# A change to a kernel

A Trainium2 kernel in raw Bass. Each change is traced through the code before it is run; then its result is given, and at the end why.

## The kernel

This version passes the check below. Parts that the changes do not touch are left out, as marked.

~~~python
from contextlib import ExitStack
import numpy as np
import concourse.bass as bass
from concourse import mybir
ALU = mybir.AluOpType
ACT = mybir.ActivationFunctionType
F32 = mybir.dt.float32
F32R = mybir.dt.float32r
BF16 = mybir.dt.bfloat16
I32 = mybir.dt.int32
AX_X = mybir.AxisListType.X
P = 128
BANK = 512
SLAB = 256
EPS = 1e-5
# ... lines 16 to 18 left out
        self.nc, self.at, self.end = nc, start, end
    def tile(self, name, shape, dtype=F32):
        size = {F32: 4, F32R: 4, I32: 4, BF16: 2}[dtype]
        for n in shape[1:]:
            size *= n
        t = self.nc.alloc_sbuf_tensor_at(name, list(shape), dtype, offset=self.at)
        self.at += (size + 31) // 32 * 32
        assert self.at <= self.end, (name, self.at, self.end)
        return t
# ... lines 28 to 32 left out
):
    TOK, DM = x.shape
    DI = conv_b.shape[0]
    NS = A_log.shape[1]
    R = W_dt.shape[0]
    HD = Wq.shape[1]
    DH = P
    NH = HD // DH
    INTER = gate_idx_T.shape[1]
    NLUT = lut.shape[0]
    NT = TOK // P
    KD = DM // P
    CT = DI // P
    NB = TOK // BANK
# ... lines 47 to 51 left out
    MW = [min(P, INTER - m * P) for m in range(FM)]
    with ExitStack() as ctx:
        sem = lambda name: ctx.enter_context(nc.semaphore(name))
        psum = ctx.enter_context(nc.psum_tensor("psum", [P, 8, BANK], F32))
        base = (nc.sbuf_base + 31) // 32 * 32
# ... lines 57 to 63 stand in the diff
        half_neg = keep.tile("half_neg", [P, NT])
        ones_col = keep.tile("ones_col", [P, 1])
        stats = keep.tile("stats", [P, NT, 6])
# ... lines 67 to 72 stand in the diff
        convb_half = keep.tile("convb_half", [P, CT])
        bdt = keep.tile("bdt", [P, CT])
        dskip = keep.tile("dskip", [P, CT])
        alog = keep.tile("alog", [P, CT, NS])
        aneg = keep.tile("aneg", [P, CT, NS])
        carry = keep.tile("carry", [P, CT, NS])
        bq_t = keep.tile("bq_t", [P, NH])
        bk_t = keep.tile("bk_t", [P, NH])
        bv_t = keep.tile("bv_t", [P, NH])
        bo_row = keep.tile("bo_row", [P, DM])
        res = keep.tile("res", [P, NT, DM])
        xn_at = keep.at
        xn = keep.tile("xn", [P, NT, DM])
        xnT_at = keep.at
        xnT = keep.pair("xnT", [P, KD, TOK])
        def cursor(at, end=top):
            return SbufPlan(nc, at, end)
        mp = cursor(keep.at)
        wx = mp.pair("wx", [P, CT, R + 2 * NS])
        wdt = mp.pair("wdt", [P, DI])
        wout = mp.pair("wout", [P, CT, DM])
# ... lines 94 to 96 left out
        inner = (inner_hi_t, mp.tile("inner_lo", [P, CT, TOK], F32R))
        rp = cursor(raws, mp.at)
        wx_raw = rp.tile("wx_raw", [P, CT, R + 2 * NS])
        wdt_raw = rp.tile("wdt_raw", [P, DI])
        wout_raw = rp.tile("wout_raw", [P, CT, DM])
# ... lines 102 to 128 stand in the diff
        sz2 = cursor(shared).tile("sz2", [P, CT, TOK])
        assert pre.at <= top - 4 * P
        dtin = cursor(xn_at).pair("dtin", [P, 1, TOK])
        softp = taps
        HALF = TOK // 2
        dt = cursor(xnT_at, keep.at).tile("dt", [P, CT, TOK])
        sp = cursor(rings_at, rings_end)
        rows = [sp.tile(f"rows{i}", [P, 2, HALF]) for i in range(3)]
# ... lines 137 to 175 left out
        probs = [ap_.tile(f"probs{i}", [P, TOK]) for i in range(2)]
        qstage = [qstage0, cursor(late).tile("qstage1", [P, HH, NH, HTOK])]
        pT.append(cursor(top - 2 * 4 * NT * SLAB).pair("pT1", [P, NT, SLAB]))
        q_raw = [xn[:, i * NT // 2:(i + 1) * NT // 2].rearrange("p t c -> p (t c)").rearrange(
# ... lines 180 to 189 stand in the diff
        carried = sem("carried")
# ... lines 191 to 196 stand in the diff
        consts_cast = sem("consts_cast")
        out_stored = sem("out_stored")
        spilled = [sem(f"spilled{i}") for i in range(3)]
        dve_own = sem("dve_own")
        act_own = sem("act_own")
        pool_own = sem("pool_own")
        ln_stats, ln_mv, ln_rstd, ln_xn, ln_turned, ln_hi, ln_lo = (
# ... lines 204 to 211 stand in the diff
         softp_done, relu_done, dt_done, dtu_done, decay_done, drive_done, scanned,
         weighed, y_added, y_read, inner_f, inner_hi, inner_a_lo, inner_b_lo, op_made, res1) = (
            sem(n) for n in (
                "xz_made", "tap_mid", "conv_done", "tanh_done", "gated", "xc_hi", "xc_lo", "xd_made", "xd_hi",
                "xd_lo", "dtp_made", "softp_done", "relu_done", "dt_done", "dtu_done", "decay_done", "drive_done", "scanned", "weighed", "y_added", "y_read", "inner_f", "inner_hi",
# ... lines 217 to 228 left out
        def product(e, acc, pairs, first=True, last=True):
            n = len(pairs)
            for i, ((wh, wl), (mh, ml)) in enumerate(pairs):
                e.matmul(acc, wh, mh, start=first and i == 0, stop=False)
                e.matmul(acc, wh, ml, start=False, stop=False)
                mm = e.matmul(acc, wl, mh, start=False, stop=last and i == n - 1)
            return mm
        def cut(pair, *ix):
            return tuple(t[ix] for t in pair)
        def split_hi_pool(e, hi, src):
            return e.tensor_scalar(hi, src, 1.0, 0.0, ALU.mult, ALU.add)
        def split_lo(e, lo, src, hi):
            return e.tensor_tensor(lo, src, f32(hi), ALU.subtract)
        builds = []
# ... lines 243 to 249 left out
        NBUILD = len(builds)
        row_groups = lambda b: (builds[b][3] + RG - 1) // RG
        idx_loads = lambda b: KG * (1 if builds[b][3] % RG == 0 else 2)
        idx_upto = lambda b: 16 * sum(idx_loads(a) for a in range(b % 2, b + 1, 2))
# ... lines 254 to 268 stand in the diff
            s, c = divmod(j, CT)
# ... lines 270 to 291 left out
        def all_spilled(e):
            for i in range(3):
                e.wait_ge(spilled[i], 32 * ((NBUILD + 2 - i) // 3))
# ... lines 295 to 380 left out
        def load_w(e, n):
# ... lines 382 to 384 left out
            cols = slice(r * 2 * DH, (r + 1) * 2 * DH)
            src = Wo[cols, :] if name == "wo" else (Wk if name == "wk" else Wv)[:, cols]
            e.dma_start(w_raw[:], src.rearrange("(k p) n -> p k n", p=P)).then_inc(ld["w"], 16)
        def load_rows(e, s):
            if s >= 3:
                e.wait_ge(drive_done, CT * (s - 2))
# ... lines 391 to 399 stand in the diff
                wait_cast(e, b - 2)
            whole = parts // RG
            for k in range(KG):
                at = slice(k * RG, (k + 1) * RG)
                e.dma_start(idx_t[b % 2][at, 0:whole * cols].rearrange("r (j c) -> r j c", c=cols),
                            src[0:whole * RG].rearrange("(j r) c -> r j c", r=RG)).then_inc(ld[f"idx{b % 2}"], 16)
                if parts > whole * RG:
                    e.dma_start(idx_t[b % 2][k * RG:k * RG + parts - whole * RG, whole * cols:(whole + 1) * cols],
                                src[whole * RG:parts]).then_inc(ld[f"idx{b % 2}"], 16)
        def spill(e, b):
            dram, where, _, parts, cols = builds[b]
            e.wait_ge(weight_lo, b + 1)
            for i, t in enumerate(built[b % 3]):
                e.dma_start(dram[i][where], f32(t[0:parts, 0:cols])).then_inc(spilled[b % 3], 16)
        @block.sync
# ... lines 415 to 455 stand in the diff
            load_wq(e, 1)
# ... lines 457 to 478 left out
        def turn_normed(e, L, g):
# ... lines 480 to 482 left out
            for t in range(2):
                for k in range(KD):
                    mm = e.transpose(psum[:, turn_bank(L, g), (2 * t + k) * P:(2 * t + k + 1) * P],
                                     xn[:, 2 * g + t, k * P:(k + 1) * P], ident[:])
            mm.then_inc(ln_turned, 1)
        def made_weight(e, b):
            _, _, _, parts, cols = builds[b]
            e.wait_ge(masks_made, KK * (b + 1))
            if b == 0:
                e.wait_ge(lut_made, 1)
            if b >= 2:
                e.wait_ge(weight_lo, b - 1)
            else:
                e.wait_ge(ln_lo, 3 + b)
            for k in range(KK):
                for l in range(3):
                    for j in range(row_groups(b)):
                        mm = e.matmul(psum[j * RG:(j + 1) * RG, 6 + b % 2, 0:cols], lutw[:, l * KK + k],
                                      masks[b % 2][k][:, j * cols:(j + 1) * cols],
# ... lines 502 to 508 stand in the diff
                    e.wait_ge(win_z_lo if m else win_x_lo, 1)
# ... lines 510 to 548 stand in the diff
            made = lambda b: made_weight(e, b)
            xz(0)
            xz(1)
            made(0)
            xz(2)
            made(1)
# ... lines 555 to 576 stand in the diff
            e.wait_ge(relu_done, CT)
            e.wait_ge(softp_done, CT)
            for j in sum_order:
# ... lines 580 to 589 left out
                    turn_normed(e, 1, 0)
# ... lines 591 to 597 stand in the diff
                e.wait_ge(mw_lo, 3)
# ... lines 599 to 773 left out
        def turned_high(e, L, g):
            e.wait_ge(ln_turned, 4 * L + g + 1)
            src, dst = turn_views(L, g)
            nc.scalar.activation(dst[0], src, ACT.Copy).then_inc(ln_hi, 1)
        def act_layer_norm(e, L):
# ... lines 779 to 791 stand in the diff
                    e.wait_ge(gated, m - 1)
                if m < CT:
                    e.wait_ge(conv_done, m + 1)
# ... lines 795 to 810 stand in the diff
                    e.wait_ge(gated, 2 * CT)
                e.wait_ge(dtp_made, c + 1)
                if c >= 2:
                    e.wait_ge(dt_done, c - 1)
                t = softp[c % 2]
                nc.scalar.activation(t[:], two(dt_slot(c)), ACT.Abs, bias=bdt[:, c:c + 1]).then_inc(act_own, 1)
                e.wait_ge(act_own, 2 * c + 1)
# ... lines 818 to 826 stand in the diff
                if b >= 3:
                    e.wait_ge(spilled[b % 3], 32 * (b // 3))
                nc.scalar.activation(built[b % 3][0][0:parts, 0:cols], psum[0:parts, 6 + b % 2, 0:cols],
# ... lines 830 to 879 stand in the diff
                if j >= 2:
                    e.wait_ge(scanned, j - 1)
                nc.scalar.activation(decay[j % 2], dt[:, c, half * HALF:(half + 1) * HALF], ACT.Exp,
                                     scale=aneg[:, c, s % NS:s % NS + 1]).then_inc(decay_done, 1)
            def carry_state(j):
                s, c = divmod(j, CT)
                e.wait_ge(scanned, j + 1)
                nc.scalar.activation(carry[:, c, s:s + 1], state[j % 4][:, HALF - 1:HALF],
                                     ACT.Copy).then_inc(carried, 1)
# ... lines 889 to 895 stand in the diff
                    e.wait_ge(weighed, dve_upto_step[CT * s - 1])
# ... lines 897 to 902 stand in the diff
                if 1 <= j <= CT * NS:
# ... lines 904 to 1012 left out
        def value_views(s):
            h, g = divmod(s, NT // 2)
            dst = [t[:, h % 2, g * SLAB:(g + 1) * SLAB] for t in oT[h // 2 % 2]]
# ... lines 1016 to 1029 stand in the diff
            nc.scalar.activation(wdt[0][:], wdt_raw[:], ACT.Copy).then_inc(mw_hi, 1)
            e.wait_ge(ld["wout"], 16)
            nc.scalar.activation(wout[0][:], wout_raw[:], ACT.Copy).then_inc(mw_hi, 1)
# ... lines 1033 to 1038 left out
        def ln_statistics(e, L, g, ready):
            for i in (2 * g, 2 * g + 1):
                e.wait_ge(*ready(i))
                nc.vector.bn_stats(stats[:, i], res[:, i]).then_inc(ln_stats, 1)
            for i in (2 * g, 2 * g + 1):
                e.wait_ge(ln_stats, NT * L + i + 1)
                nc.vector.bn_aggr(mean_var[:, i], stats[:, i]).then_inc(ln_mv, 1)
# ... lines 1046 to 1050 left out
        def dve_layer_norm(e, L, ready, residual=lambda i: None):
            for g in range(NT // 2 + 2):
                if g < NT // 2:
                    residual(2 * g)
                    residual(2 * g + 1)
                    ln_statistics(e, L, g, ready)
                if 1 <= g <= NT // 2:
                    ln_normalise(e, L, g - 1)
                if g >= 2:
                    turned_low(e, L, g - 2)
        def turned_low(e, L, g):
            e.wait_ge(ln_hi, 4 * L + g + 1)
            src, dst = turn_views(L, g)
            nc.vector.tensor_tensor(dst[1], src, f32(dst[0]), ALU.subtract).then_inc(ln_lo, 1)
        def dve_masks(e, b):
            wait_cast(e, b)
            if b >= 2:
                e.wait_ge(weight_made, b - 1)
# ... lines 1069 to 1084 stand in the diff
                own[0] += 1
                e.wait_ge(dve_own, own[0])
                if l < 2:
                    nc.vector.tensor_tensor(lut_rest[l][:], rest[:], limbs[:, l], ALU.subtract).then_inc(dve_own, 1)
                    own[0] += 1
                    rest = lut_rest[l]
                    e.wait_ge(dve_own, own[0])
            n = 3 * KK
            nc.vector.tensor_tensor(
                lutw[:], same_row[:].rearrange("p (o r) -> p o r", o=1).broadcast_to([P, n, RG]),
# ... lines 1095 to 1122 stand in the diff
                e.wait_ge(act_own, 2 * c + 1)
                nc.vector.tensor_scalar(dt[:, c], two(dt_slot(c)), bdt[:, c:c + 1], 0.0,
                                        ALU.add, ALU.max).then_inc(relu_done, 1)
            def add_parts(c):
                e.wait_ge(softp_done, c + 1)
# ... lines 1128 to 1134 stand in the diff
            conv(1)
            gate(0)
            conv(2)
# ... lines 1138 to 1185 stand in the diff
                e.wait_ge(drive_done, j + 1)
# ... lines 1187 to 1207 left out
            def skip(c, half):
                cols = slice(half * HALF, (half + 1) * HALF)
# ... lines 1210 to 1212 left out
                nc.vector.scalar_tensor_tensor(out=dtu[:, c, cols], in0=xc[:, c, cols], scalar=dskip[:, c:c + 1],
                                               in1=psum[:, c], op0=ALU.mult, op1=ALU.add).then_inc(y_read, 1)
            def silu_gate(c, half):
                cols = slice(half * HALF, (half + 1) * HALF)
# ... lines 1217 to 1223 stand in the diff
            for j in range(steps + 1):
# ... lines 1225 to 1230 stand in the diff
                    dt_times_x(c, 1)
# ... lines 1232 to 1254 left out
        own = [0]
# ... lines 1256 to 1313 left out
        def dve_attention(e):
# ... lines 1315 to 1370 left out
            for n in range(NH * NT):
# ... lines 1372 to 1380 left out
                if n < NT:
                    nc.vector.tensor_tensor(res[:, n], res[:, n], bo_row[:], ALU.add).then_inc(bo_added, 1)
            value_lo(NH * NT - 1)
            dve_layer_norm(e, 3, lambda i: (unit_done, unit_no[("O", NP - 1, i // 2)] + 1),
                           lambda i: None if i % 2 else unit(("O", NP - 1, i // 2)))
        @block.vector
        def _(e):
# ... lines 1388 to 1406 stand in the diff
            dve_ffn(e, 1)
        def pool_rstd(e, L, g):
            two = slice(2 * g, 2 * g + 2)
            e.wait_ge(ln_mv, NT * L + 2 * g + 2)
# ... lines 1411 to 1415 left out
        def pool_layer_norm(e, L):
            e.wait_ge(consts_made, 3)
            for g in range(NT // 2):
                pool_rstd(e, L, g)
        pown = [0]
# ... lines 1421 to 1489 left out
        def _(e):
            nc.gpsimd.memset(ident[:], 0.0).then_inc(pool_own, 1)
            nc.gpsimd.memset(causal[:], 0.0).then_inc(pool_own, 1)
            nc.gpsimd.memset(half_neg[:], -0.5).then_inc(consts_made, 1)
            e.wait_ge(pool_own, 2)
            pown[0] += 2
            nc.gpsimd.affine_select(out=ident[:], in_=ident[:], compare_op=ALU.not_equal, fill=1.0, base=0,
# ... lines 1497 to 1507 stand in the diff
                pool_lo(e, w[1][:], raw[:], w[0][:], mw_lo)
            def xc_low(m):
                if m == 0:
# ... lines 1511 to 1526 stand in the diff
                cols = slice(half * HALF, (half + 1) * HALF)
# ... lines 1528 to 1533 stand in the diff
                    e.wait_ge(y_added, sum_place[pool_steps[n - 2]] + 1)
                nc.gpsimd.tensor_tensor(pool_weighted[n % 2], state[j % 4], c_row[j // CT % 3],
                                        ALU.mult).then_inc(pool_weighed, 1)
            for j in range(2 * CT * NS):
                s, c = divmod(j, CT)
                half = s // NS
# ... lines 1540 to 1586 left out
~~~

## The check

Each version is built for the chip and then run in the instruction-level simulator with its race detector on. The run must end, and the outputs must be finite and agree with the reference within bounds. A version can fail by a data race, a semaphore race, a deadlock, NaN or inf, wrong values, a read of memory that it has not written, or a refusal by the build. The simulator fills memory that was never written with NaN and refuses most reads of bytes that still belong to an earlier tile.

## Change 1, to the kernel above

~~~diff
--- before.py
+++ after.py
@@ -57,7 +57,6 @@
         top = nc.sbuf_usable_end // 32 * 32
         keep = SbufPlan(nc, base, top)
         ident = keep.tile("ident", [P, P])
-        ident_r = keep.tile("ident_r", [P, P], F32R)
         ident_b = keep.tile("ident_b", [P, P], BF16)
         causal = SbufPlan(nc, top - 4 * P, top).tile("causal", [P, P])
         causal_b = keep.tile("causal_b", [P, P], BF16)
@@ -67,6 +66,8 @@
         mean_var = keep.tile("mean_var", [P, NT, 2])
         var_eps = keep.tile("var_eps", [P, NT])
         rstd = keep.tile("rstd", [P, NT])
+        neg_mean = keep.tile("neg_mean", [P, NT])
+        shift = keep.tile("shift", [P, NT])
         convw = keep.tile("convw", [P, CT, 3])
         convw_half = keep.tile("convw_half", [P, CT, 3])
         convb = keep.tile("convb", [P, CT])
@@ -102,27 +103,32 @@
         building = mp.at
         dtu = mp.tile("dtu", [P, CT, TOK])
         rings_at = mp.at
-        mp.at += 9 * 4 * TOK
+        mp.at += 9 * 4 * TOK + 128
         rings_end = mp.at
-        bp = cursor(building, mp.at)
+        bp = cursor(building, rings_at)
         BW = INTER // 2
         KG, RG = 4, 32
         KK = NLUT // KG
-        idx_t = [bp.tile(f"idx{i}", [P, KG * BW], I32) for i in range(2)]
-        idx_b = [bp.tile(f"idx_b{i}", [P, KG * BW], BF16) for i in range(2)]
-        masks = [[bp.tile(f"mask{k}_{i}", [P, KG * BW], BF16) for k in range(KK)] for i in range(2)]
+        halves = [bp, cursor(rings_at + 12 * TOK, rings_at + 28 * TOK)]
+        masks = [[halves[i].tile(f"mask{k}_{i}", [P, KG * BW], BF16) for k in range(KK)] for i in range(2)]
+        idx_b = [halves[i].tile(f"idx_b{i}", [P, KG * BW], BF16) for i in range(2)]
+        lut_row = bp.tile("lut_row", [P, NLUT])
         lut_sel = bp.tile("lut_sel", [P, KK])
         lut_rest = [bp.tile(f"lut_rest{i}", [P, KK]) for i in range(2)]
         limbs = bp.tile("limbs", [P, 3, KK], BF16)
         group = bp.tile("group", [P, 1])
         same_row = bp.tile("same_row", [P, RG])
         lutw = bp.tile("lutw", [P, 3 * KK, RG], BF16)
-        bp = cursor(mp.at - 3 * 2 * 4 * BW, mp.at)
+        bp = cursor(rings_at, rings_at + 12 * TOK)
+        idx_t = [bp.tile(f"idx{i}", [P, KG * BW], I32) for i in range(2)]
+        bp = cursor(rings_at + 28 * TOK, rings_end)
         built = [bp.pair(f"built{i}", [P, BW]) for i in range(3)]
-        bc = mp.tile("bc", [2 * NS, TOK])
+        TQ = TOK // 4
+        bc = mp.tile("bc", [P, TQ])
         shared = mp.at
         pre = cursor(shared)
         win_raw = pre.tile("win_raw", [P, KD, 2 * DI])
+        pre.at += 8 * TOK
         win = pre.pair("win", [P, KD, 2 * DI])
         taps = [pre.tile(f"taps{i}", [P, TOK]) for i in range(2)]
         tanh_xz = [pre.tile(f"tanh_xz{i}", [P, TOK]) for i in range(2)]
@@ -180,10 +186,10 @@
             "p (c t) -> p c t", c=NH) for i in range(2)]
         wgu_dram = [nc.dram_tensor(f"wgu_dram{i}", [P, KD, 2 * INTER], F32, kind="Internal").ap() for i in range(2)]
         wdn_dram = [nc.dram_tensor(f"wdn_dram{i}", [P, FM, DM], F32, kind="Internal").ap() for i in range(2)]
-        bc_dram = nc.dram_tensor("bc_dram", [2 * NS, TOK], F32, kind="Internal").ap()
+        bc_dram = nc.dram_tensor("bc_dram", [4, 2, NS, TQ], F32, kind="Internal").ap()
         q_dram = nc.dram_tensor("q_dram", [NH, P, NH * HTOK], F32, kind="Internal").ap()
         ld = {n: sem("ld_" + n) for n in (
-            "x0", "x1", "x2", "x3", "win", "small", "scan", "lut", "bias", "wx", "wdt", "wout", "idx0", "idx1",
+            "x0", "x1", "x2", "x3", "win", "winz", "small", "scan", "lut", "bias", "wx", "wdt", "wout", "idx0", "idx1",
             "wgu", "wdn", "w", "wq0", "wq1", "q0", "q1", "rows0", "rows1", "rows2")}
         bc_copied, bc_stored, c_ready, pool_weighed = (
             sem(n) for n in ("bc_copied", "bc_stored", "c_ready", "pool_weighed"))
@@ -191,6 +197,7 @@
         q_start_stored, q_half_stored, q_end_stored = (
             sem(n) for n in ("q_start_stored", "q_half_stored", "q_end_stored"))
         wq_hi = sem("wq_hi")
+        ln_shift = sem("ln_shift")
         consts_made = sem("consts_made")
         ones_made = sem("ones_made")
         group_made = sem("group_made")
@@ -204,8 +211,8 @@
             sem(n) for n in ("ln_stats", "ln_mv", "ln_rstd", "ln_xn", "ln_turned", "ln_hi", "ln_lo"))
         win_hi, win_x_lo, win_z_lo = sem("win_hi"), sem("win_x_lo"), sem("win_z_lo")
         mw_hi, mw_lo = sem("mw_hi"), sem("mw_lo")
-        lut_made, act_cast, pool_cast, masks_made, weight_made, weight_hi, weight_lo = (
-            sem(n) for n in ("lut_made", "act_cast", "pool_cast", "masks_made", "weight_made", "weight_hi",
+        lut_made, idx_cast, masks_made, weight_made, weight_hi, weight_lo = (
+            sem(n) for n in ("lut_made", "idx_cast", "masks_made", "weight_made", "weight_hi",
                              "weight_lo"))
         small_done = sem("small_done")
         (xz_made, tap_mid, conv_done, tanh_done, gated, xc_hi, xc_lo, xd_made, xd_hi, xd_lo, dtp_made,
@@ -254,15 +261,16 @@
         def wide(t, b):
             return t[:, 0:row_groups(b) * builds[b][4]]
         def wait_cast(e, b):
-            if b % 2:
-                e.wait_ge(pool_cast, b // 2 + 1)
-            else:
-                e.wait_ge(act_cast, b // 2 + 1)
+            e.wait_ge(idx_cast, b + 1)
         def wait_cast_inputs(e, b):
             e.wait_ge(ld[f"idx{b % 2}"], idx_upto(b))
             if b >= 2:
                 e.wait_ge(masks_made, KK * (b - 1))
-        dt_slot = lambda c: 2 * CT + 1 + c + c // 2
+        slot = lambda n: 2 * (n % 3)
+        xz_slot = lambda m: slot(m) if m < 2 * CT - 1 else slot(2)
+        X_SLOT, BC_BANK = slot(1), slot(2)
+        dt_slot = lambda c: slot(c % 2)
+        two = lambda at: psum[:, at:at + 2].rearrange("p a b -> p (a b)")
         STEPS = 2 * CT * NS
         LAG = 3
         def pool_weighs(j):
@@ -391,9 +399,11 @@
                 e.wait_ge(c_ready, s - 2)
                 e.wait_ge(pool_weighed, pool_upto_step[CT * (s - 2) - 1])
             half, n = divmod(s, NS)
-            src = bc_dram.rearrange("(w n) t -> w n t", w=2)[:, n, half * HALF:(half + 1) * HALF]
-            e.dma_start(rows[s % 3][:], src.rearrange("(o w) t -> o w t", o=1).broadcast_to(
-                [P, 2, HALF])).then_inc(ld[f"rows{s % 3}"], 16)
+            for w in range(2):
+                src = bc_dram[2 * half:2 * half + 2, w, n]
+                e.dma_start(rows[s % 3][:, w].rearrange("p (j t) -> p j t", j=2),
+                            src.rearrange("(o j) t -> o j t", o=1).broadcast_to(
+                                [P, 2, TQ])).then_inc(ld[f"rows{s % 3}"], 16)
         def load_indices(e, b):
             _, _, src, parts, cols = builds[b]
             if b >= 2:
@@ -415,41 +425,47 @@
         def _(e):
             for g in range(NT // 2):
                 e.dma_start(res[:, 2 * g:2 * g + 2], x_t[:, 2 * g:2 * g + 2]).then_inc(ld[f"x{g}"], 16)
-            e.dma_start(win_raw[:], W_in.rearrange("(k p) n -> p k n", p=P)).then_inc(ld["win"], 16)
+            win_in = W_in.rearrange("(k p) n -> p k n", p=P)
+            e.dma_start(win_raw[:, :, 0:DI], win_in[:, :, 0:DI]).then_inc(ld["win"], 16)
             load_indices(e, 0)
-            load_indices(e, 1)
+            e.dma_start(lut_row[:], lut.rearrange("(o n) -> o n", o=1).broadcast_to([P, NLUT])).then_inc(ld["lut"], 16)
+            e.dma_start(win_raw[:, :, DI:2 * DI], win_in[:, :, DI:2 * DI]).then_inc(ld["winz"], 16)
             with nc.allow_non_contiguous_dma(reason="small vectors"):
                 e.dma_start(convw[:], conv_w.rearrange("(c p) o k -> p c (o k)", p=P)).then_inc(ld["small"], 16)
                 e.dma_start(convb[:], conv_b.rearrange("(c p) -> p c", p=P)).then_inc(ld["small"], 16)
+                load_indices(e, 1)
                 e.dma_start(wx_raw[:], W_x.rearrange("(c p) n -> p c n", p=P)).then_inc(ld["wx"], 16)
                 e.dma_start(wdt_raw[:], W_dt).then_inc(ld["wdt"], 16)
-                e.dma_start(wout_raw[:], W_out.rearrange("(c p) n -> p c n", p=P)).then_inc(ld["wout"], 16)
                 load_indices(e, 2)
-                load_indices(e, 3)
                 for t, v in ((bdt, b_dt), (dskip, D)):
                     e.dma_start(t[:], v.rearrange("(c p) -> p c", p=P)).then_inc(ld["scan"], 16)
                 e.dma_start(alog[:], A_log.rearrange("(c p) s -> p c s", p=P)).then_inc(ld["scan"], 16)
-            for b in range(4, NBUILD + 3):
-                if b < NBUILD:
-                    load_indices(e, b)
+                load_indices(e, 3)
+                e.dma_start(wout_raw[:], W_out.rearrange("(c p) n -> p c n", p=P)).then_inc(ld["wout"], 16)
+            for b in range(4, NBUILD):
+                load_indices(e, b)
+                if b == 2 * CT + 1:
+                    e.wait_ge(bc_copied, 1)
+                    for j in range(4):
+                        e.dma_start(bc_dram[j].rearrange("w n t -> (w n) t"),
+                                    bc[j * 2 * NS:(j + 1) * 2 * NS]).then_inc(bc_stored, 16)
                 spill(e, b - 4)
-                if b == 2 * CT + 3:
-                    e.wait_ge(bc_copied, 1)
-                    e.dma_start(bc_dram, bc[:]).then_inc(bc_stored, 16)
-            spill(e, NBUILD - 1)
-            e.wait_ge(weight_made, NBUILD)
-            e.wait_ge(bc_stored, 16)
+            e.wait_ge(idx_cast, NBUILD)
+            e.wait_ge(bc_stored, 64)
             for s in range(3):
                 load_rows(e, s)
+            for b in range(NBUILD - 4, NBUILD):
+                spill(e, b)
             e.wait_ge(dt_done, CT)
             all_spilled(e)
             load_ffn_weights(e, 0)
-            with nc.allow_non_contiguous_dma(reason="small vectors"):
-                for t, v in ((bq_t, bq), (bk_t, bk), (bv_t, bv)):
-                    e.dma_start(t[:], v.rearrange("(c p) -> p c", p=P)).then_inc(ld["bias"], 16)
-                e.dma_start(bo_row[:], bo.rearrange("(o n) -> o n", o=1).broadcast_to([P, DM])).then_inc(ld["bias"], 16)
             for s in range(3, 2 * NS):
                 load_rows(e, s)
+                if s == NS:
+                    with nc.allow_non_contiguous_dma(reason="small vectors"):
+                        for t, v in ((bq_t, bq), (bk_t, bk), (bv_t, bv)):
+                            e.dma_start(t[:], v.rearrange("(c p) -> p c", p=P)).then_inc(ld["bias"], 16)
+                    e.dma_start(bo_row[:], bo.rearrange("(o n) -> o n", o=1).broadcast_to([P, DM])).then_inc(ld["bias"], 16)
             e.wait_ge(op_made, NT)
             load_wq(e, 0)
             load_w(e, 0)
@@ -502,7 +518,6 @@
                                       start=k == 0 and l == 0, stop=k == KK - 1 and l == 2)
             mm.then_inc(weight_made, 1)
         def pe_mamba(e):
-            slot = lambda n: 2 * (n % 3)
             def xz(m):
                 if m in (0, CT):
                     e.wait_ge(win_hi, 1 + m // CT)
@@ -510,39 +525,42 @@
                 if 3 <= m < 3 + CT:
                     e.wait_ge(conv_done, m - 2)
                 if m >= 3 + CT:
-                    e.wait_ge(gated, m - 2)
+                    e.wait_ge(gated, CT + 2)
                 for n in range(NB):
                     if m == 0:
                         e.wait_ge(ln_lo, 2 * n + 2)
-                    mm = product(e, psum[:, slot(m) + n], [
+                    mm = product(e, psum[:, xz_slot(m) + n], [
                         (cut(win, slice(None), k, slice(m * P, (m + 1) * P)),
                          cut(xnT, slice(None), k, slice(n * BANK, (n + 1) * BANK))) for k in range(KD)])
                 mm.then_inc(xz_made, 1)
-            def x_dbl(m):
-                a, b, at = ((0, R, 2 * CT), (R, R + 2 * NS, 2 * CT + 3))[m]
-                if m == 0:
-                    e.wait_ge(mw_hi, 2)
-                    e.wait_ge(mw_lo, 2)
-                    e.wait_ge(gated, 2 * CT - 2)
-                    e.wait_ge(xc_lo, CT)
-                else:
-                    e.wait_ge(xd_lo, 1)
+            def x_dbl_step():
+                e.wait_ge(mw_hi, 2)
+                e.wait_ge(mw_lo, 2)
+                e.wait_ge(gated, CT + 1)
+                e.wait_ge(xc_lo, CT)
                 for n in range(NB):
-                    mm = product(e, psum[0:b - a, slot(at) + n], [
-                        (cut(wx, slice(None), c, slice(a, b)),
+                    mm = product(e, psum[:, X_SLOT + n], [
+                        (cut(wx, slice(None), c, slice(0, R)),
                          cut(inner, slice(None), c, slice(n * BANK, (n + 1) * BANK))) for c in range(CT)])
+                mm.then_inc(xd_made, 1)
+            def x_dbl_rows():
+                e.wait_ge(gated, 2 * CT)
+                for c in range(CT):
+                    for i, (w, x) in enumerate(((0, 0), (0, 1), (1, 0))):
+                        for j in range(4):
+                            mm = e.matmul(psum[j * 2 * NS:(j + 1) * 2 * NS, BC_BANK, 0:TQ], wx[w][:, c, R:R + 2 * NS],
+                                          inner[x][:, c, j * TQ:(j + 1) * TQ], start=c == 0 and i == 0,
+                                          stop=c == CT - 1 and i == 2)
                 mm.then_inc(xd_made, 1)
             def dt_raw(c):
                 if c == 0:
+                    e.wait_ge(gated, 2 * CT - 1)
                     e.wait_ge(xd_lo, 1)
-                    e.wait_ge(gated, 2 * CT - 1)
-                elif c == 1:
-                    e.wait_ge(gated, 2 * CT)
-                else:
+                if c >= 2:
                     e.wait_ge(relu_done, c - 1)
                     e.wait_ge(softp_done, c - 1)
                 for n in range(NB):
-                    mm = product(e, psum[:, slot(dt_slot(c)) + n], [
+                    mm = product(e, psum[:, dt_slot(c) + n], [
                         (cut(wdt, slice(None), slice(c * P, (c + 1) * P)),
                          dtin_cut(n))])
                 mm.then_inc(dtp_made, 1)
@@ -555,22 +573,22 @@
             xz(3)
             xz(4)
             xz(5)
+            xz(6)
+            x_dbl_step()
             made(2)
-            xz(6)
+            xz(7)
             made(3)
-            xz(7)
-            x_dbl(0)
+            dt_raw(0)
+            dt_raw(1)
+            x_dbl_rows()
             made(4)
             made(5)
-            dt_raw(0)
-            dt_raw(1)
+            dt_raw(2)
             made(6)
-            x_dbl(1)
+            dt_raw(3)
             made(7)
             made(8)
-            dt_raw(2)
             made(9)
-            dt_raw(3)
             for b in range(10, NBUILD):
                 made(b)
             e.wait_ge(consts_cast, 2)
@@ -591,7 +609,7 @@
                 if c == CT - 2 and s == NS + 11:
                     turn_normed(e, 1, 1)
         def wait_rows(e, s):
-            e.wait_ge(ld[f"rows{s % 3}"], 16 * (s // 3 + 1))
+            e.wait_ge(ld[f"rows{s % 3}"], 32 * (s // 3 + 1))
         def way_out(e, i):
             if i == 0:
                 e.wait_ge(mw_hi, 3)
@@ -779,13 +797,11 @@
             for g in range(NT // 2):
                 turned_high(e, L, g)
         def act_mamba(e):
-            slot = lambda n: 2 * (n % 3)
-            two = lambda n: psum[:, slot(n):slot(n) + 2].rearrange("p a b -> p (a b)")
             def tap(m):
                 e.wait_ge(xz_made, m + 1)
                 if m >= 2:
                     e.wait_ge(gated, m - 1)
-                nc.scalar.activation(taps[m % 2][:], two(m), ACT.Identity, bias=convb_half[:, m:m + 1],
+                nc.scalar.activation(taps[m % 2][:], two(xz_slot(m)), ACT.Identity, bias=convb_half[:, m:m + 1],
                                      scale=convw_half[:, m, 1:2]).then_inc(tap_mid, 1)
             def tanh(m):
                 if m >= 2:
@@ -795,16 +811,16 @@
                     nc.scalar.activation(tanh_xz[m % 2][:], taps[m % 2][:], ACT.Tanh).then_inc(tanh_done, 1)
                 else:
                     e.wait_ge(xz_made, m + 1)
-                    nc.scalar.activation(tanh_xz[m % 2][:], two(m), ACT.Tanh, scale=0.5).then_inc(tanh_done, 1)
+                    nc.scalar.activation(tanh_xz[m % 2][:], two(xz_slot(m)), ACT.Tanh, scale=0.5).then_inc(tanh_done, 1)
             def xc_high(m):
                 e.wait_ge(gated, m + 1)
                 nc.scalar.activation(inner[0][:, m], xc[:, m], ACT.Copy).then_inc(xc_hi, 1)
             def x_dbl_high(m):
                 e.wait_ge(xd_made, m + 1)
                 if m == 0:
-                    nc.scalar.activation(dtin[0][:, 0, 0:TOK], two(2 * CT), ACT.Copy).then_inc(xd_hi, 1)
+                    nc.scalar.activation(dtin[0][:, 0, 0:TOK], two(X_SLOT), ACT.Copy).then_inc(xd_hi, 1)
                 else:
-                    nc.scalar.activation(bc[:], two(2 * CT + 3)[0:2 * NS], ACT.Copy).then_inc(bc_copied, 1)
+                    nc.scalar.activation(bc[:], psum[:, BC_BANK, 0:TQ], ACT.Copy).then_inc(bc_copied, 1)
             def softplus_part(c):
                 if c == 0:
                     e.wait_ge(ld["scan"], 48)
@@ -818,9 +834,6 @@
                 nc.scalar.activation(t[:], t[:], ACT.Exp, scale=-1.0).then_inc(act_own, 1)
                 e.wait_ge(act_own, 2 * c + 2)
                 nc.scalar.activation(t[:], t[:], ACT.Ln, bias=ones_col[:]).then_inc(softp_done, 1)
-            def cast(b):
-                wait_cast_inputs(e, b)
-                nc.scalar.activation(wide(idx_b[b % 2], b), wide(idx_t[b % 2], b), ACT.Copy).then_inc(act_cast, 1)
             def high(b):
                 _, _, _, parts, cols = builds[b]
                 e.wait_ge(weight_made, b + 1)
@@ -830,50 +843,39 @@
                                      ACT.Copy).then_inc(weight_hi, 1)
             e.wait_ge(small_done, 1)
             e.wait_ge(ones_made, 1)
-            cast(0)
             tap(0)
             tap(1)
             tanh(0)
-            cast(2)
             tap(2)
             tanh(1)
             xc_high(0)
             tap(3)
             tanh(2)
+            xc_high(1)
             high(0)
-            xc_high(1)
             tanh(3)
+            xc_high(2)
             high(1)
-            xc_high(2)
             tanh(4)
             xc_high(3)
             tanh(5)
-            cast(4)
+            tanh(6)
+            x_dbl_high(0)
             high(2)
-            tanh(6)
+            tanh(7)
+            nc.scalar.preload_act_table_set("natural_log_exp_and_others")
+            softplus_part(0)
             high(3)
-            tanh(7)
-            cast(6)
-            x_dbl_high(0)
-            nc.scalar.preload_act_table_set("natural_log_exp_and_others")
-            high(4)
-            cast(8)
-            high(5)
-            softplus_part(0)
-            high(6)
             x_dbl_high(1)
             softplus_part(1)
-            high(7)
-            cast(10)
-            high(8)
+            high(4)
+            high(5)
             softplus_part(2)
-            high(9)
-            cast(12)
+            high(6)
             softplus_part(3)
-            for b in range(10, NBUILD):
+            nc.scalar.activation(aneg[:], alog[:], ACT.Exp).then_inc(act_own, 1)
+            for b in range(7, NBUILD):
                 high(b)
-            e.wait_ge(ld["scan"], 48)
-            nc.scalar.activation(aneg[:], alog[:], ACT.Exp).then_inc(act_own, 1)
             def decay_of(j):
                 s, c = divmod(j, CT)
                 half = s // NS
@@ -889,7 +891,6 @@
             e.wait_ge(relu_done, CT)
             e.wait_ge(dt_done, CT)
             e.wait_ge(small_done, 2)
-            e.wait_ge(weight_lo, NBUILD)
             def c_copy(s):
                 wait_rows(e, s)
                 if s:
@@ -897,6 +898,7 @@
                 nc.scalar.activation(c_psum, c_row[s % 3], ACT.Copy).then_inc(c_ready, 1)
             decay_of(0)
             decay_of(1)
+            e.wait_ge(weight_lo, NBUILD)
             c_copy(0)
             for j in range(2 * CT * NS):
                 s, c = divmod(j, CT)
@@ -1016,14 +1018,24 @@
             return dst, psum[:, job_bank(s), 0:SLAB]
         @block.scalar
         def _(e):
-            with nc.allow_non_contiguous_dma(reason="small vectors"):
-                table = lut.rearrange("(o n k) -> o n k", o=1, k=KG)
-                for k in range(KG):
-                    e.dma_start(lut_sel[k * RG:(k + 1) * RG], table[:, :, k].broadcast_to([RG, KK])).then_inc(ld["lut"], 16)
-            e.wait_ge(ld["win"], 16)
-            for cols in (slice(0, DI), slice(DI, 2 * DI)):
+            def normalise(g):
+                for i in (2 * g, 2 * g + 1):
+                    e.wait_ge(ln_shift, g + 1)
+                    nc.scalar.activation(xn[:, i], res[:, i], ACT.Identity, bias=shift[:, i:i + 1],
+                                         scale=rstd[:, i:i + 1]).then_inc(ln_xn, 1)
+            def win_high(name, cols):
+                e.wait_ge(ld[name], 16)
                 nc.scalar.activation(win[0][:, :, cols], win_raw[:, :, cols], ACT.Copy).then_inc(win_hi, 1)
-            act_layer_norm(e, 0)
+            normalise(0)
+            normalise(1)
+            turned_high(e, 0, 0)
+            win_high("win", slice(0, DI))
+            normalise(2)
+            turned_high(e, 0, 1)
+            normalise(3)
+            turned_high(e, 0, 2)
+            turned_high(e, 0, 3)
+            win_high("winz", slice(DI, 2 * DI))
             e.wait_ge(ld["wx"], 16)
             nc.scalar.activation(wx[0][:], wx_raw[:], ACT.Copy).then_inc(mw_hi, 1)
             e.wait_ge(ld["wdt"], 16)
@@ -1069,16 +1081,16 @@
             for k in range(KK):
                 nc.vector.tensor_scalar(wide(masks[b % 2][k], b), wide(idx_b[b % 2], b), float(KG * k), group[:, 0:1],
                                         ALU.subtract, ALU.is_equal).then_inc(masks_made, 1)
-        def dve_weight_low(e, b):
-            _, _, _, parts, cols = builds[b]
-            hi, lo = (t[0:parts, 0:cols] for t in built[b % 3])
-            e.wait_ge(weight_hi, b + 1)
-            nc.vector.tensor_tensor(lo, psum[0:parts, 6 + b % 2, 0:cols], f32(hi), ALU.subtract).then_inc(weight_lo, 1)
         def dve_lut(e):
             nc.vector.tensor_reduce(same_row[:], ident[:].rearrange("p (k r) -> p r k", r=RG), AX_X,
                                     ALU.add).then_inc(dve_own, 1)
             own[0] += 1
-            e.wait_ge(ld["lut"], 16 * KG)
+            e.wait_ge(ld["lut"], 16)
+            for k in range(KG):
+                at = slice(k * RG, (k + 1) * RG)
+                nc.vector.tensor_copy(lut_sel[at], lut_row[at].rearrange("p (a b) -> p a b", b=KG)[:, :, k]).then_inc(dve_own, 1)
+                own[0] += 1
+            e.wait_ge(dve_own, own[0])
             rest = lut_sel
             for l in range(3):
                 nc.vector.tensor_copy(limbs[:, l], rest[:]).then_inc(dve_own, 1)
@@ -1095,28 +1107,27 @@
                 limbs[:].rearrange("p l (k o) -> p (l k) o", o=1).broadcast_to([P, n, RG]),
                 ALU.mult).then_inc(lut_made, 1)
         def dve_mamba(e):
-            slot = lambda n: 2 * (n % 3)
-            two = lambda n: psum[:, slot(n):slot(n) + 2].rearrange("p a b -> p (a b)")
             def conv(m):
                 t = taps[m % 2]
                 e.wait_ge(tap_mid, m + 1)
-                nc.vector.scalar_tensor_tensor(out=t[:, 1:TOK], in0=two(m)[:, 0:TOK - 1], scalar=convw_half[:, m, 0:1],
+                nc.vector.scalar_tensor_tensor(out=t[:, 1:TOK], in0=two(xz_slot(m))[:, 0:TOK - 1], scalar=convw_half[:, m, 0:1],
                                                in1=t[:, 1:TOK], op0=ALU.mult, op1=ALU.add).then_inc(dve_own, 1)
                 own[0] += 1
                 e.wait_ge(dve_own, own[0])
-                nc.vector.scalar_tensor_tensor(out=t[:, 0:TOK - 1], in0=two(m)[:, 1:TOK], scalar=convw_half[:, m, 2:3],
+                nc.vector.scalar_tensor_tensor(out=t[:, 0:TOK - 1], in0=two(xz_slot(m))[:, 1:TOK], scalar=convw_half[:, m, 2:3],
                                                in1=t[:, 0:TOK - 1], op0=ALU.mult, op1=ALU.add).then_inc(conv_done, 1)
             def gate(m):
                 e.wait_ge(tanh_done, m + 1)
-                if m >= CT + 2:
-                    e.wait_ge(xz_made, 2 * CT)
-                src = taps[m % 2][:] if m < CT else two(m)
+                if m == CT:
+                    e.wait_ge(win_x_lo, 1)
+                    e.wait_ge(win_z_lo, 1)
+                src = taps[m % 2][:] if m < CT else two(xz_slot(m))
                 dst = xc[:, m] if m < CT else sz2[:, m - CT]
                 nc.vector.scalar_tensor_tensor(out=dst, in0=tanh_xz[m % 2][:], scalar=1.0, in1=src,
                                                op0=ALU.add, op1=ALU.mult).then_inc(gated, 1)
             def x_dbl_low():
                 e.wait_ge(xd_hi, 1)
-                nc.vector.tensor_tensor(dtin[1][:, 0, 0:TOK], two(2 * CT), f32(dtin[0][:, 0, 0:TOK]),
+                nc.vector.tensor_tensor(dtin[1][:, 0, 0:TOK], two(X_SLOT), f32(dtin[0][:, 0, 0:TOK]),
                                         ALU.subtract).then_inc(xd_lo, 1)
             def relu_part(c):
                 e.wait_ge(dtp_made, c + 1)
@@ -1128,7 +1139,7 @@
                 e.wait_ge(relu_done, c + 1)
                 nc.vector.tensor_tensor(dt[:, c], dt[:, c], softp[c % 2][:], ALU.add).then_inc(dt_done, 1)
             e.wait_ge(group_made, KG)
-            mask, low = (lambda b: dve_masks(e, b)), (lambda b: dve_weight_low(e, b))
+            mask = lambda b: dve_masks(e, b)
             mask(0)
             mask(1)
             conv(0)
@@ -1138,48 +1149,35 @@
             gate(1)
             conv(3)
             gate(2)
-            low(0)
             gate(3)
+            gate(4)
+            gate(5)
             mask(2)
-            low(1)
-            gate(4)
+            gate(6)
             mask(3)
-            gate(5)
             mask(4)
-            low(2)
-            gate(6)
+            x_dbl_low()
             mask(5)
-            low(3)
             gate(7)
-            x_dbl_low()
-            mask(6)
-            low(4)
-            mask(7)
-            low(5)
             e.wait_ge(ld["scan"], 48)
             relu_part(0)
-            mask(8)
-            low(6)
+            mask(6)
             relu_part(1)
             add_parts(0)
-            mask(9)
-            low(7)
-            low(8)
-            mask(10)
+            mask(7)
             relu_part(2)
             add_parts(1)
-            mask(11)
-            low(9)
+            mask(8)
             relu_part(3)
             add_parts(2)
-            mask(12)
-            low(10)
+            mask(9)
             add_parts(3)
-            mask(13)
-            for b in range(11, NBUILD):
-                low(b)
+            mask(10)
             e.wait_ge(act_own, 2 * CT + 1)
             nc.vector.tensor_scalar(aneg[:], aneg[:], -1.0, None, ALU.mult).then_inc(small_done, 1)
+            mask(11)
+            mask(12)
+            mask(13)
             def scan(j):
                 s, c = divmod(j, CT)
                 e.wait_ge(decay_done, j + 1)
@@ -1217,7 +1215,7 @@
                 e.wait_ge(y_read, CT * half + c + 1)
                 nc.vector.scalar_tensor_tensor(out=dtu[:, c, cols], in0=dtu[:, c, cols], scalar=0.5,
                                                in1=sz2[:, c, cols], op0=ALU.mult, op1=ALU.mult).then_inc(inner_f, 1)
-            all_spilled(e)
+            e.wait_ge(weight_made, NBUILD)
             for c in range(CT):
                 dt_times_x(c, 0)
             steps = 2 * CT * NS
@@ -1225,6 +1223,8 @@
                 s, c = divmod(j, CT)
                 if j < steps:
                     scan(j)
+                if j == 1:
+                    all_spilled(e)
                 if j >= 1 and not pool_weighs(j - 1):
                     weigh(j - 1)
                 if s == 2:
@@ -1388,19 +1388,21 @@
             nc.vector.memset(ones_col[:], 1.0).then_inc(ones_made, 1)
             for k in range(KG):
                 nc.vector.memset(group[k * RG:(k + 1) * RG], float(k)).then_inc(group_made, 1)
-            e.wait_ge(consts_made, 2)
-            dve_lut(e)
-            dve_layer_norm(e, 0, lambda i: (ld[f"x{i // 2}"], 16))
+            e.wait_ge(consts_made, 3)
+            nc.vector.tensor_copy(ident_b[:], ident[:]).then_inc(consts_cast, 1)
+            nc.vector.tensor_copy(causal_b[:], causal[:]).then_inc(consts_cast, 1)
+            for g in range(NT // 2):
+                ln_statistics(e, 0, g, lambda i: (ld[f"x{i // 2}"], 16))
+            turned_low(e, 0, 0)
             e.wait_ge(win_hi, 1)
             split_lo(nc.vector, win[1][:, :, 0:DI], win_raw[:, :, 0:DI], win[0][:, :, 0:DI]).then_inc(win_x_lo, 1)
+            for g in range(1, NT // 2):
+                turned_low(e, 0, g)
+            dve_lut(e)
             e.wait_ge(ld["small"], 32)
             nc.vector.tensor_scalar(convw_half[:], convw[:], 0.5, None, ALU.mult).then_inc(dve_own, 1)
             own[0] += 1
             nc.vector.tensor_scalar(convb_half[:], convb[:], 0.5, None, ALU.mult).then_inc(small_done, 1)
-            e.wait_ge(consts_made, 3)
-            nc.vector.tensor_copy(ident_r[:], ident[:]).then_inc(consts_cast, 1)
-            nc.vector.tensor_copy(ident_b[:], ident[:]).then_inc(consts_cast, 1)
-            nc.vector.tensor_copy(causal_b[:], causal[:]).then_inc(consts_cast, 1)
             dve_mamba(e)
             dve_ffn(e, 0)
             dve_attention(e)
@@ -1497,11 +1499,23 @@
                                     pattern=[[-1, P]], channel_multiplier=1).then_inc(consts_made, 1)
             nc.gpsimd.affine_select(out=causal[:], in_=causal[:], compare_op=ALU.is_ge, fill=MASKED, base=0,
                                     pattern=[[-1, P]], channel_multiplier=1).then_inc(consts_made, 1)
-            pool_layer_norm(e, 0)
+            def statistics(g):
+                two = slice(2 * g, 2 * g + 2)
+                e.wait_ge(ln_mv, 2 * g + 2)
+                nc.gpsimd.tensor_scalar(var_eps[:, two], mean_var[:, two, 1], 1.0, EPS,
+                                        ALU.mult, ALU.add).then_inc(pool_own, 1)
+                nc.gpsimd.tensor_scalar(neg_mean[:, two], mean_var[:, two, 0], -1.0, 0.0,
+                                        ALU.mult, ALU.add).then_inc(pool_own, 1)
+                pown[0] += 2
+                e.wait_ge(pool_own, pown[0] - 1)
+                nc.gpsimd.tensor_tensor(rstd[:, two], var_eps[:, two], half_neg[:, two], ALU.pow).then_inc(ln_rstd, 1)
+                e.wait_ge(pool_own, pown[0])
+                e.wait_ge(ln_rstd, g + 1)
+                nc.gpsimd.tensor_tensor(shift[:, two], neg_mean[:, two], rstd[:, two], ALU.mult).then_inc(ln_shift, 1)
             def cast(b):
                 wait_cast_inputs(e, b)
                 nc.gpsimd.tensor_scalar(wide(idx_b[b % 2], b), wide(idx_t[b % 2], b), 1.0, 0.0, ALU.mult,
-                                        ALU.add).then_inc(pool_cast, 1)
+                                        ALU.add).then_inc(idx_cast, 1)
             def mamba_low(n):
                 w, raw = ((wx, wx_raw), (wdt, wdt_raw), (wout, wout_raw))[n]
                 e.wait_ge(mw_hi, n + 1)
@@ -1511,16 +1525,50 @@
                     e.wait_ge(mw_lo, 3)
                 e.wait_ge(xc_hi, m + 1)
                 pool_lo(e, inner[1][:, m], xc[:, m], inner[0][:, m], xc_lo)
+            def low(b):
+                _, _, _, parts, cols = builds[b]
+                hi, lo = (t[0:parts, 0:cols] for t in built[b % 3])
+                e.wait_ge(weight_hi, b + 1)
+                split_lo(nc.gpsimd, lo, psum[0:parts, 6 + b % 2, 0:cols], hi).then_inc(weight_lo, 1)
+            for g in range(NT // 2):
+                statistics(g)
+            cast(0)
+            cast(1)
             e.wait_ge(win_hi, 2)
-            cast(1)
             pool_lo(e, win[1][:, :, DI:2 * DI], win_raw[:, :, DI:2 * DI], win[0][:, :, DI:2 * DI], win_z_lo)
-            for n in range(3):
-                mamba_low(n)
+            mamba_low(0)
+            mamba_low(1)
+            cast(2)
+            mamba_low(2)
             cast(3)
-            for m in range(CT):
-                xc_low(m)
-            for b in range(5, NBUILD, 2):
-                cast(b)
+            xc_low(0)
+            xc_low(1)
+            low(0)
+            xc_low(2)
+            low(1)
+            xc_low(3)
+            cast(4)
+            cast(5)
+            low(2)
+            low(3)
+            cast(6)
+            cast(7)
+            low(4)
+            low(5)
+            cast(8)
+            low(6)
+            cast(9)
+            low(7)
+            cast(10)
+            low(8)
+            cast(11)
+            low(9)
+            cast(12)
+            low(10)
+            cast(13)
+            low(11)
+            low(12)
+            low(13)
             e.wait_ge(weight_made, NBUILD)
             def inner_low(c, half):
                 e.wait_ge(inner_hi, CT * half + c + 1)
@@ -1528,6 +1576,8 @@
                 pool_lo(e, inner[1][:, c, cols], dtu[:, c, cols], inner[0][:, c, cols], inner_a_lo)
             def pool_weigh(j):
                 n = pool_steps.index(j)
+                if n == 0:
+                    all_spilled(e)
                 e.wait_ge(scanned, j + 1)
                 wait_rows(e, j // CT)
                 if n >= 2:
~~~

### Trace

1. Hunks in order.
 - SBUF plan: `ident_r` goes; `neg_mean` and `shift` come. The ring area grows by 128 bytes. `masks`, `idx_b`, `idx_t`, `built` and `lut_row` are laid out anew, `bc` becomes `[P, TQ]`, and `win` moves by 8*TOK.
 - DRAM and semaphores: `bc_dram` becomes `[4, 2, NS, TQ]`; `winz`, `ln_shift` and `idx_cast` come; `act_cast` and `pool_cast` go.
 - PSUM slots: `xz_slot`, `X_SLOT`, `BC_BANK`, `dt_slot` and a shared `two`.
 - Sync queue: `load_rows` makes two DMAs; W_in is loaded in halves; loads, stores and spills are reordered.
 - TensorE: `x_dbl_step`, `x_dbl_rows`, new waits, new order; `wait_rows` counts 32.
 - ScalarE: casts go, normalisation comes in, `weight_lo` wait moves after two decays.
 - VectorE: `dve_weight_low` goes, the lookup table comes from `lut_row`, the order changes, and the `all_spilled` wait is split.
 - GpSimd: `statistics`, all casts, and a new `low(b)`.

2. Sizes. `NB = TOK // BANK`, and `two` joins two banks, so TOK is 1024, NT 8 and TQ 256. `dtin` is a `[P, 1, TOK]` pair and the product into `psum[:, X_SLOT + n]` fills all partitions only with R = 128. The four groups `j * 2 * NS` fill 128 partitions with NS = 16, which agrees with `bc` as `[P, TQ]`.

3. Does `built` fit? The cursor spans `rings_at + 28 * TOK` to `rings_at + 36 * TOK + 128`, which is 8320 bytes. Six tiles take that much if one is at most 1386 bytes before rounding. INTER is not printed, so the total cannot be formed; `tile` asserts the end. `ident_r` frees 512 bytes per partition, while the two small tiles take 32 each.

4. Row loads. Each of the two DMAs in `load_rows` adds 16, so a row set adds 32. `wait_rows` asks `32 * (s // 3 + 1)`: 32 for s = 0, 64 for s = 3, and 352 for s = 31, the eleventh use of rows1. Four `bc` stores give 64, and the queue waits `e.wait_ge(bc_stored, 64)` before the first row load. The layout agrees: partition j*32 + w*16 + n holds quarter j, and half h reads quarters 2h and 2h+1. This closes.

5. Indices. `load_indices` for b >= 2 calls `wait_cast(e, b - 2)`, now `idx_cast >= b - 1`. GpSimd casts run 0, 1, 2 ... 13 in program order, one increment each. All come from one engine, so the count names the cast. For b = 4 the queue needs three casts, and cast 2 sits after `mamba_low(1)`. `wait_cast_inputs` for b = 2 needs `masks_made >= KK`, given by `mask(0)` at the start of `dve_mamba`. No cycle shows here.

6. Normalisation. ScalarE waits `ln_shift >= g + 1`. GpSimd issues `rstd` after waiting for `var_eps`, and `shift` after waiting for `neg_mean` and for `ln_rstd >= g + 1`. Thus scale and bias are both written before the read, and bias + scale*x equals (x - mean)*rstd. This gives eight `ln_xn` increments, one per tile.

7. PSUM slots. xz(6) lands in bank pair 0 and xz(7) in pair 4; pair 2 takes `x_dbl_step`. Is pair 2 free then? xz(4) used it, and `e.wait_ge(gated, CT + 1)` covers gate(4), whose read is the last of xz(4). xz(6) waits `gated >= 6`, so gate(3) and gate(5) have retired. xz(7) in pair 4 succeeds xz(5), also covered by `gated >= 6`. `x_dbl_rows` in bank 4 waits `gated >= 8`, after gate(7). dt_raw(0) in pair 0 waits `gated >= 7`, after gate(6), and dt_raw(1) in pair 2 has `xd_lo` behind it. dt_raw(2) waits `relu_done` and `softp_done` of unit 0. Readers and writers are ordered in each case.

8. `x_dbl_rows` opens four groups in one bank. Each covers 32 partitions starting at 0, 32, 64 or 96, hence its own quadrant. The Trainium skill's PSUM page states that a zero region is the bank times the quadrants written, so one group's first matmul does not clear another's bits.

9. Table. `lut_row` is loaded across all partitions, and each group k copies column k of the KG-wide view into its own 32 partitions. The wait `ld["lut"] >= 16` matches one DMA, and `dve_own` covers the four copies before `limbs`. The starts 0, 32, 64 and 96 are the same for input and output.

10. The moved weight residual. VectorE formerly issued `nc.vector.tensor_tensor(lo, psum[0:parts, 6 + b % 2, 0:cols], f32(hi), ALU.subtract)`. The replacement is `split_lo(nc.gpsimd, lo, psum[0:parts, 6 + b % 2, 0:cols], hi).then_inc(weight_lo, 1)`. `split_lo` is printed as `return e.tensor_tensor(lo, src, f32(hi), ALU.subtract)`. With e = `nc.gpsimd`, the first tensor input is a slice of `psum`, allocated by `nc.psum_tensor("psum", [P, 8, BANK], F32)`. For b = 0 this is bank 6, for b = 1 bank 7, for b = 13 bank 7. Does any line put an SBUF copy between? None does: the argument is the PSUM slice itself.

11. Is that operand legal? The Trainium skill's PSUM page states that GpSimd has no read or write port to PSUM and that an operation with such an operand fails the back end's verifier. The surrounding GpSimd work keeps to this: `pool_weigh` reads `c_row[j // CT % 3]`, whereas ScalarE makes `c_psum` separately, and `pool_lo(e, inner[1][:, m], xc[:, m], ...)` reads named SBUF tiles. So `low(0)` through `low(13)` are fourteen instructions the engine cannot carry out.

12. Remaining places. `weight_lo` still counts one per b in order, so `spill`, `made_weight` and ScalarE's wait keep their meaning. In GpSimd's order, `low(b)` carries no wait on `spilled`, but it follows `weight_hi >= b + 1`, and `high(b)` waits `spilled[b % 3]` for b >= 3. `all_spilled` now stands before GpSimd's first weigh and at j = 1 on VectorE; which state and ring bytes the early scan writes depends on lines left out.

13. Weighing. Slots, row counts and cast order hold as far as printed. The PSUM operand on GpSimd is certain on every schedule and is met while the kernel is being built, before any run could show a race or a stall. The forecast is a refusal by the build at the first `low(b)`.

Verdict before the run: the build refuses it (chance of passing: 3 in 100).

### Result

The version was refused by the build.

~~~text
ValueError: I-12100 (InstTensorTensor): ins[0], tensor 'psum', is in PSUM, which the Pool engine (nc.gpsimd) cannot read or write, and the compiler refuses it. Issue this instruction on nc.vector or nc.scalar, or give it a tensor in SBUF
  line 1491, in hybrid_block: @block.gpsimd
  line 1546, in _: low(0)
  line 1532, in low: split_lo(nc.gpsimd, lo, psum[0:parts, 6 + b % 2, 0:cols], hi).then_inc(weight_lo, 1)
  line 248, in split_lo: return e.tensor_tensor(lo, src, f32(hi), ALU.subtract)
~~~

## Trying a fix

Steps 10 and 11 found this fault. The message's `ins[0], tensor 'psum'` is the slice `psum[0:parts, 6 + b % 2, 0:cols]` of line 1532, met from `low(0)` on line 1546. It reaches `e.tensor_tensor` on line 248 with `e` as `nc.gpsimd`.

~~~diff
--- before.py
+++ after.py
@@ -1141,4 +1141,9 @@
             e.wait_ge(group_made, KG)
             mask = lambda b: dve_masks(e, b)
+            def low(b):
+                _, _, _, parts, cols = builds[b]
+                hi, lo = (t[0:parts, 0:cols] for t in built[b % 3])
+                e.wait_ge(weight_hi, b + 1)
+                split_lo(nc.vector, lo, psum[0:parts, 6 + b % 2, 0:cols], hi).then_inc(weight_lo, 1)
             mask(0)
             mask(1)
@@ -1151,5 +1156,7 @@
             gate(2)
             gate(3)
+            low(0)
             gate(4)
+            low(1)
             gate(5)
             mask(2)
@@ -1158,25 +1165,37 @@
             mask(4)
             x_dbl_low()
+            low(2)
             mask(5)
             gate(7)
             e.wait_ge(ld["scan"], 48)
             relu_part(0)
+            low(3)
             mask(6)
             relu_part(1)
+            low(4)
             add_parts(0)
+            low(5)
             mask(7)
             relu_part(2)
             add_parts(1)
+            low(6)
             mask(8)
             relu_part(3)
             add_parts(2)
+            low(7)
             mask(9)
             add_parts(3)
+            low(8)
             mask(10)
             e.wait_ge(act_own, 2 * CT + 1)
             nc.vector.tensor_scalar(aneg[:], aneg[:], -1.0, None, ALU.mult).then_inc(small_done, 1)
+            low(9)
             mask(11)
+            low(10)
             mask(12)
+            low(11)
             mask(13)
+            low(12)
+            low(13)
             def scan(j):
                 s, c = divmod(j, CT)
@@ -1526,9 +1545,4 @@
                 e.wait_ge(xc_hi, m + 1)
                 pool_lo(e, inner[1][:, m], xc[:, m], inner[0][:, m], xc_lo)
-            def low(b):
-                _, _, _, parts, cols = builds[b]
-                hi, lo = (t[0:parts, 0:cols] for t in built[b % 3])
-                e.wait_ge(weight_hi, b + 1)
-                split_lo(nc.gpsimd, lo, psum[0:parts, 6 + b % 2, 0:cols], hi).then_inc(weight_lo, 1)
             for g in range(NT // 2):
                 statistics(g)
@@ -1544,30 +1558,8 @@
             xc_low(0)
             xc_low(1)
-            low(0)
             xc_low(2)
-            low(1)
             xc_low(3)
-            cast(4)
-            cast(5)
-            low(2)
-            low(3)
-            cast(6)
-            cast(7)
-            low(4)
-            low(5)
-            cast(8)
-            low(6)
-            cast(9)
-            low(7)
-            cast(10)
-            low(8)
-            cast(11)
-            low(9)
-            cast(12)
-            low(10)
-            cast(13)
-            low(11)
-            low(12)
-            low(13)
+            for b in range(4, NBUILD):
+                cast(b)
             e.wait_ge(weight_made, NBUILD)
             def inner_low(c, half):
~~~

VectorE may read PSUM, and `weight_lo` still rises once per b behind `weight_hi`. Each `low(b)` stands before `mask(b + 4)`, which needs `made(b + 2)`, and `low(3)` follows `gate(7)` and `relu_part(0)`, so the traced waits close without a cycle. Risks are faults hidden by the early refusal, such as `x_dbl_rows` writing four partition groups in F32R. They weigh moderately against passing. Chance of passing: 72 in 100.

The patched version was refused by the build.

~~~text
DOES NOT COMPILE: (Matmult: I-1019)Source Kernel "kernel:"File "kernel.py",line 551 [INTERNAL_ERROR] [NCC_IXCG864] ISA check failed
 6# 0x000055B16404859B in bin/walrus_driver
[cut]
~~~

### A second try, on top of the first

The first fault is gone: no PSUM operand on GpSimd is named, and the back end now refuses what that fault hid. Counted from the hunk that begins at line 525, `kernel.py` line 551 is the `e.matmul` in `x_dbl_rows`. The message, cut after its stack, says only `ISA check failed`. That line sends F32R operands to `psum[j * 2 * NS:(j + 1) * 2 * NS, BC_BANK, 0:TQ]`, 32 partitions starting at 0, 32, 64 or 96. The Trainium skill's PSUM page states that float32r matmuls force all column groups, so starts above 0 are the likely offence. The change's new layout brought them in; the former `x_dbl(1)` started at 0. A repair that keeps `bc` as `[P, TQ]` can have outputs starting at 0 and the quarters spread afterwards. ScalarE's copies do that and keep `bc` small.

~~~diff
--- before.py
+++ after.py
@@ -446,5 +446,5 @@
                 load_indices(e, b)
                 if b == 2 * CT + 1:
-                    e.wait_ge(bc_copied, 1)
+                    e.wait_ge(bc_copied, 4)
                     for j in range(4):
                         e.dma_start(bc_dram[j].rearrange("w n t -> (w n) t"),
@@ -546,10 +546,8 @@
             def x_dbl_rows():
                 e.wait_ge(gated, 2 * CT)
-                for c in range(CT):
-                    for i, (w, x) in enumerate(((0, 0), (0, 1), (1, 0))):
-                        for j in range(4):
-                            mm = e.matmul(psum[j * 2 * NS:(j + 1) * 2 * NS, BC_BANK, 0:TQ], wx[w][:, c, R:R + 2 * NS],
-                                          inner[x][:, c, j * TQ:(j + 1) * TQ], start=c == 0 and i == 0,
-                                          stop=c == CT - 1 and i == 2)
+                for n in range(NB):
+                    mm = product(e, psum[0:2 * NS, BC_BANK + n], [
+                        (cut(wx, slice(None), c, slice(R, R + 2 * NS)),
+                         cut(inner, slice(None), c, slice(n * BANK, (n + 1) * BANK))) for c in range(CT)])
                 mm.then_inc(xd_made, 1)
             def dt_raw(c):
@@ -821,5 +819,7 @@
                     nc.scalar.activation(dtin[0][:, 0, 0:TOK], two(X_SLOT), ACT.Copy).then_inc(xd_hi, 1)
                 else:
-                    nc.scalar.activation(bc[:], psum[:, BC_BANK, 0:TQ], ACT.Copy).then_inc(bc_copied, 1)
+                    for j in range(4):
+                        nc.scalar.activation(bc[j * 2 * NS:(j + 1) * 2 * NS], two(BC_BANK)[0:2 * NS, j * TQ:(j + 1) * TQ],
+                                             ACT.Copy).then_inc(bc_copied, 1)
             def softplus_part(c):
                 if c == 0:
~~~

The matmuls take the former form, 32 output partitions from partition 0, which the passing kernel built. Bank 5 was last read by `gate(7)`, covered by `gated >= 8`. Four copies raise `bc_copied` to 4, and the store waits for that. New risks are the copies from quadrant 0 into other quadrants and a left-out reader of `bc_copied`. Beyond them, the run has not yet tested races or row layout. Chance of passing: 72 in 100.

The patched version passed the check.

The run confirms that the patched version builds and agrees with the reference; it was not run on a chip. The patch cures both refusals. It gives up weight residuals on GpSimd and the four-group packing of `x_dbl_rows` in one bank, while `bc` keeps its compact layout. Blaming the output start stays a likely reading: the patch also widened each matmul from `TQ` to `BANK` columns, and no run parted the two.

## Why change 1 failed

The message and the Trainium skill's PSUM page give the first rule: the Pool engine cannot read or write PSUM. Before the change, `dve_weight_low` kept the subtraction on VectorE, which may read PSUM.

The runs showed a second refusal behind it, at the matmul of `x_dbl_rows`. The likely rule is from the same page: a float32r matmul forces all column groups, so an output of 32 partitions that starts at 32, 64 or 96 does not fit it. The former `x_dbl(1)` was protected by starting at partition 0, and `made_weight`, which does write 32-partition groups at such starts, uses BF16 operands. Separate zero regions keep the accumulation bits of the groups apart, but they do not make the instruction legal.

On a chip. The build refuses this version, so no program exists and nothing reaches a chip.

The trace in hindsight. The forecast of a refusal at the first `low(b)` was right. Steps 10 and 11 decided it.

Step 7, "xz(6) waits `gated >= 6`", is false: that wait applies from `m >= 3 + CT`, which is 7, so only xz(7) has it. xz(6) waits `conv_done >= 4`, which covers conv(3), the last reader of pair 0.

Step 3, "at most 1386 bytes before rounding", is false: 1386 rounds to 1408, and six take 8448 of 8320 bytes; the limit is 1376.

Step 8 weighed the zero regions of the four groups in `x_dbl_rows` and did not ask whether F32R operands allow those output starts; the build refused that matmul next. The two-part row loads of step 4, and the early scan that step 12 left open, stand unchanged in the patched version, which passed.

To carry over. When work moves to the Pool engine, check the memory of every operand it takes along: one that VectorE read straight from PSUM must stay on an engine that can read PSUM, or needs an SBUF copy first. When a matmul's output moves to another partition group, check that its operand dtype allows that start, as well as its accumulation bits.
